# A change to a kernel

A Trainium2 kernel in raw Bass. Each change is traced through the code before it is run; then its result is given, and at the end why.

## The inputs

From the reference program:

~~~python
kernel_name = 'mk_cond_resid_d4_seqx_r2_3bbf1d'
~~~

The reference program's inputs, by name, type and shape:

~~~text
x: float32 [128, 128, 2048]
cond_128: float32 [128, 128]
fside_S_0: float32 [128]
L0_cond_weight: float32 [128, 32, 9]
L0_cond_c_weight: float32 [128, 128]
L1_cond_W0: float32 [128, 128]
L1_cond_b0: float32 [128]
L1_cond_W1: float32 [128, 128]
L1_cond_b1: float32 [128]
L1_cond_W2: float32 [128, 8]
L1_cond_b2: float32 [8]
L1_cond_weight: float32 [8, 128, 128, 1]
L1_cond_bias_k: float32 [8, 128]
L2_cond_weight: float32 [128, 32, 9]
L2_cond_c_weight: float32 [128, 128]
L3_cond_W0: float32 [128, 128]
L3_cond_b0: float32 [128]
L3_cond_W1: float32 [128, 128]
L3_cond_b1: float32 [128]
L3_cond_W2: float32 [128, 8]
L3_cond_b2: float32 [8]
L3_cond_weight: float32 [8, 128, 128, 1]
L3_cond_bias_k: float32 [8, 128]
~~~

## The kernel

This version passes the check below. Parts that the changes do not touch are left out, as marked.

~~~python
from contextlib import ExitStack
import concourse.bass as bass
from concourse import mybir
F32 = mybir.dt.float32
ALU = mybir.AluOpType
ACT = mybir.ActivationFunctionType
AX = mybir.AxisListType
P = 128
GROUPS = 4
CG = P // GROUPS
PH = 4
PAR = 2
BLOCK = PH * PAR
BANK = 512
PB = 2
PRODUCTS = 4
ONLY_EVEN, BOTH, SIGNED, ONLY_ODD = range(PRODUCTS)
PROD_ORDER = (BOTH, SIGNED, ONLY_EVEN, ONLY_ODD)
A, B_HALF = 0, 1
LOWER, UPPER = slice(0, P // 2), slice(P // 2, P)
LEADING, TRAILING = (0, 1), (2, 3)
CONV_SIGNALS = 8
COPIES = 3
def conditioned_layers(nc, x, wide, bias_k, b2, experts, expert_rows, conv_w, out):
    B, C, L = x.shape
    PAIRS = B // PB
    EXPERTS = bias_k.shape[0]
    R = L // BLOCK
    ROW = R + 1
    XROW = L + BLOCK
    T = PB * ROW
    HALF = PH * T + 1
    SLICE = P * P // PH
    SETS = SLICE // BANK
    LEAD = 2
    assert C == P and B == P and PB * R == BANK and PAR * R == BANK and PAIRS > 4
    mix_dram = [nc.dram_tensor(f"mix_dram{m}", (B, P * P), F32).ap() for m in range(2)]
    with ExitStack() as ctx:
        def sb(name, shape, dtype=F32):
            return ctx.enter_context(nc.sbuf_tensor(name, shape, dtype))
        def sem(name):
            return ctx.enter_context(nc.semaphore(name))
# ... lines 43 to 46 left out
        shared = [sb(f"shared{v}", [P, 2, GROUPS, BANK]) for v in range(2)]
# ... lines 48 to 61 left out
        psum = ctx.enter_context(nc.psum_tensor("psum", [P, 2, 4, BANK], F32))
        rows = [diff2[:].rearrange("p n c -> p (n c)")[:, 0:SLICE], outb[:].rearrange("p b l -> p (b l)")]
        staging = y[1][:].rearrange("p j g b r -> p j (g b r)").rearrange("p j (r c) -> p j r c", r=PH)
        late_staging = shared[0][:]
        early = y[0][:].rearrange("p j g b r -> p (j g b r)").rearrange("p (n c) -> p n c", n=4)
        expert_sb = [early[:, m].rearrange("p (k o) -> p k o", k=EXPERTS) for m in range(2)]
        weighted = [early[:, 2 + m].rearrange("p (k o) -> p k o", k=EXPERTS) for m in range(2)]
        centre_taps = [mixw[v][:].rearrange("p b g o -> p (b g o)")[:, 0:BANK].rearrange("p (s c) -> p s c", s=PH)
                       for v in range(2)]
        first_home = [shared[0][:, 0], shared[0][:, 1], shared[1][:, 0], shared[1][:, 1], staging[:, 0], staging[:, 1],
                      shared[1][:, 0], shared[1][:, 1]]
        FIRST_HALF = (A, A, B_HALF, A, B_HALF, A, B_HALF, A)
        ATT_BANK = ((A, 0), (B_HALF, 3))
        wide_at = [0]
        def field(cols):
            wide_at[0] += cols
            return wide_sb[:, wide_at[0] - cols:wide_at[0]]
# ... lines 79 to 90 left out
        rows_loaded = [sem(f"rows_loaded{m}") for m in range(2)]
# ... lines 92 to 103 left out
        bias_pe = sem("bias_pe")
        bias_ready = sem("bias_ready")
        agg_pe = sem("agg_pe")
        first_taken = sem("first_taken")
        first_stored = [sem(f"first_stored{j}") for j in range(SETS)]
        next_taken = [sem(f"next_taken{v}") for v in range(2)]
        agg_stored = [sem(f"agg_stored{v}") for v in range(2)]
        picked = sem("picked")
        x_loaded = sem("x_loaded")
        diff_ready = [sem(f"diff_ready{v}") for v in range(2)]
        conv_done = [sem(f"conv_done{v}") for v in range(2)]
        shared_ready = [sem(f"shared_ready{v}") for v in range(2)]
        sums_taken = [sem(f"sums_taken{v}") for v in range(2)]
        y_ready = [sem(f"y_ready{v}") for v in range(2)]
        mix_loaded = [sem(f"mix_loaded{m}") for m in range(2)]
        mix_done = [sem(f"mix_done{m}") for m in range(2)]
        x2_ready = sem("x2_ready")
        out_ready = sem("out_ready")
        out_stored = [sem(f"out_stored{b}") for b in range(PB)]
        SMALL_LOADS = 16 * 2
        MIX_LOADS = 16 * PH
        def whole(i):
            return isinstance(i, int)
        def pipeline(eng, step):
            step(0)
            step(1)
            with nc.Fori(2, PAIRS - 2, engines=[eng.engine], hint_back_edge=True) as i:
                step(i)
            for i in range(PAIRS - 2, PAIRS + 2):
                step(i)
        def has_front(i):
            return not (whole(i) and i >= PAIRS)
        def has_middle(i):
            return not (whole(i) and not 1 <= i <= PAIRS)
        def has_back(i):
            return not (whole(i) and i < 2)
        def has_next(i):
            return not (whole(i) and i + 1 >= PAIRS)
        def diff_of(v, kind):
            if v == 0:
                return diff0[:, PROD_ORDER.index(kind)]
            return {BOTH: diff2[:, 0], SIGNED: diff2[:, 1], ONLY_EVEN: diff0[:, 0], ONLY_ODD: diff0[:, 1]}[kind]
        block = ctx.enter_context(nc.Block())
        @block.sync
        def _(sp):
            def load_x(n):
                for b in range(PB):
                    sp.dma_start(xin[:, b * XROW + PH:b * XROW + PH + L], x[PB * n + b]).then_inc(x_loaded, 16)
            def load_taps(v):
                for d, into in enumerate((prod_w[v][:, ONLY_EVEN], centre_taps[v], prod_w[v][:, ONLY_ODD])):
                    sp.dma_start(into, conv_w[v][:, d]).then_inc(taps_loaded[v], 16)
            def load_rows(m):
                for k in range(EXPERTS + 1):
                    sp.dma_start(rows[m][k::CG, :], expert_rows[m][k]).then_inc(rows_loaded[m], 16)
            def columns_of(m, j):
                return mix_dram[m].rearrange("b (r c) -> b r c", r=PH)[:, :, j * BANK:(j + 1) * BANK]
            def store_next(sets, source):
                for j in sets:
                    sp.wait_ge(next_taken[j % 2], j // 2 + 1)
                    sp.dma_start(columns_of(1, j), source[:, j % 2]).then_inc(agg_stored[j % 2], 16)
            def load_mix(m, n):
                src = mix_dram[m].rearrange("b (g i o) -> i b g o", g=GROUPS, i=CG)
                for r in range(PH):
                    sp.dma_start(mixw[m][CG * r:CG * (r + 1)], src[:, bass.ds(PB * n, PB)]
                                 ).then_inc(mix_loaded[m], 16)
            load_rows(0)
            sp.wait_ge(par_loaded, 16)
            load_taps(0)
            load_x(0)
            for j in range(SETS):
                sp.wait_ge(first_taken, j + 1)
                sp.dma_start(columns_of(0, j), first_home[j]).then_inc(first_stored[j], 16)
                if j == 3:
                    load_taps(1)
                if j == 6:
                    load_rows(1)
            sp.wait_ge(taps_ready, 1)
            for j in range(SETS):
                sp.wait_ge(first_stored[j], 16)
            load_mix(0, 0)
            sp.wait_ge(diff_ready[0], PRODUCTS)
            load_x(1)
            def step(i):
                if whole(i) and i == 0:
                    store_next((0, 1), staging)
                    sp.wait_ge(mix_done[0], PB)
                    load_mix(0, 1)
                    store_next((2, 3), staging)
                if whole(i) and i == 1:
                    store_next((4, 5), staging)
                    store_next((6, 7), late_staging)
                    for v in range(2):
                        sp.wait_ge(agg_stored[v], 16 * SETS // 2)
                    sp.wait_ge(taps_ready, 2)
                    load_mix(1, 0)
                if has_back(i):
                    for b in range(PB):
                        sp.wait_ge(out_ready, PB * (i - 2) + b + 1)
                        sp.dma_start(out[PB * (i - 2) + b], outb[:, b, :]).then_inc(out_stored[b], 16)
                    if has_middle(i):
                        sp.wait_ge(mix_done[1], PB * (i - 1))
                        load_mix(1, i - 1)
                if not (whole(i) and i + 2 >= PAIRS):
                    sp.wait_ge(diff_ready[0], PRODUCTS * (i + 2))
                    load_x(i + 2)
                if has_next(i) and not (whole(i) and i == 0):
                    sp.wait_ge(mix_done[0], PB * (i + 1))
                    load_mix(0, i + 1)
            pipeline(sp, step)
            for b in range(PB):
                sp.wait_ge(out_stored[b], 16 * PAIRS)
        @block.gpsimd
        def _(pool):
            for b in range(PB):
                pool.memset(xin[:, b * XROW:b * XROW + PH], 0.0)
                e = pool.memset(xin[:, b * XROW + PH + L:(b + 1) * XROW], 0.0)
            e.then_inc(edges_clear, 1)
            pool.memset(x2[:], 0.0).then_inc(x2_clear, 1)
            pool.wait_ge(par_loaded, 16)
            step = [0]
            def done(ins):
                step[0] += 1
                ins.then_inc(taps_step, 1)
                pool.wait_ge(taps_step, step[0])
            for v in range(2):
                middle = centre_taps[v]
                w = prod_w[v]
                pool.wait_ge(taps_loaded[v], 16 * 3)
                for s in range(PH):
                    centre = middle[:, s, CG * s:CG * (s + 1)]
                    pool.tensor_tensor(centre, centre, small_eye, ALU.add)
                done(pool.tensor_tensor(w[:, SIGNED], w[:, ONLY_EVEN], w[:, ONLY_ODD], ALU.add))
                pool.tensor_scalar(middle, middle, 0.5, None, ALU.mult)
                done(pool.tensor_scalar(w[:, SIGNED], w[:, SIGNED], 0.5, None, ALU.mult))
                done(pool.tensor_tensor(w[:, BOTH], w[:, SIGNED], middle, ALU.add))
                pool.tensor_tensor(w[:, SIGNED], middle, w[:, SIGNED], ALU.subtract).then_inc(taps_ready, 1)
        @block.tensor
        def _(pe):
            pe.wait_ge(par_loaded, 16)
            pe.wait_ge(filled, 1)
            for m in range(2):
                pe.matmul(psum[:, A, m, 0:B], par[m]["w0"], emb_sb, start=True, stop=True).then_inc(mlp_pe, 1)
            for v in range(2):
                pe.matmul(psum[:, A, 2 + v, 0:B], ctx_sb[v], emb_sb, start=True, stop=True).then_inc(ctx_pe, 1)
            for m in range(2):
                pe.wait_ge(mlp_act, 1 + m)
                pe.matmul(psum[:, A, m, 0:B], par[m]["w1"], hid[m]["h"][:], start=True, stop=True).then_inc(mlp_pe, 1)
            pe.wait_ge(small_loaded, SMALL_LOADS)
            for m in range(2):
# ... lines 253 to 264 left out
            def bias_through_experts(m):
                pe.wait_ge(experts_loaded[m], 16)
                for n in range(2):
                    mm = pe.matmul(psum[:, B_HALF, 2 * m + n, :], hid[m]["beta"][:],
                                   expert_sb[m][:, PH * n:PH * (n + 1), :], start=True, stop=True)
                mm.then_inc(through_pe, 1)
            def finish_bias(m):
                pe.wait_ge(blended, m + 1)
                into = psum[:, B_HALF, 2 * m, 0:B]
                pe.matmul(into, hid[m]["h"][:], eye_sb, start=True, stop=False)
                pe.matmul(into, eye_sb, hid[m]["beta"][:], start=False, stop=False)
                pe.matmul(into, bias_k_sb[:, m, :], hid[m]["att_t"][0:EXPERTS, :], start=False, stop=True
                          ).then_inc(bias_pe, 1)
            def aggregate(m, j, half):
                for r in range(PH):
                    mm = pe.matmul(psum[:, half, r, :], hid[m]["att_t"][CG * r:CG * r + EXPERTS + 1, :],
                                   rows[m][CG * r:CG * r + EXPERTS + 1, j * BANK:(j + 1) * BANK],
                                   start=True, stop=True)
                mm.then_inc(agg_pe, 1)
            bias_through_experts(0)
            pe.wait_ge(att_t_ready, 1)
            pe.wait_ge(rows_loaded[0], 16 * (EXPERTS + 1))
            aggregate(0, 0, FIRST_HALF[0])
            pe.wait_ge(att_t_ready, 2)
            bias_through_experts(1)
            pe.wait_ge(first_taken, 1)
            aggregate(0, 1, FIRST_HALF[1])
            finish_bias(0)
            finish_bias(1)
            pe.wait_ge(bias_ready, 2)
            aggregate(0, 2, FIRST_HALF[2])
            for j in range(3, SETS):
                pe.wait_ge(first_taken, j - 1)
                aggregate(0, j, FIRST_HALF[j])
            def conv_tile(v, kind, half, s, g, cols, start=False, stop=False):
                at = slice(CG * g, CG * (g + 1))
                moving = diff_of(v, kind).rearrange("p (s b m) -> p s b m", s=PH, b=PB)[at, s, :, 0:R]
                return pe.matmul(psum[cols, half, g, :], prod_w[v][at, kind, s, cols], moving,
                                 start=start, stop=stop, skip_group_check=True)
            def wide_set(v, kind, half, s, groups, start=False, stop=False):
                for g in groups:
                    for cols in (LOWER, UPPER):
                        mm = conv_tile(v, kind, half, s, g, cols, start, stop)
                return mm
            def divided_set(v, s, groups):
                for g in groups:
                    mm = conv_tile(v, ONLY_EVEN, A, s, g, LOWER, stop=s == 1)
                    other = conv_tile(v, ONLY_ODD, B_HALF, s + 2, g, UPPER)
                return mm
            def conv(v, n, a_free, b_free, diffs, late):
                sem_a, count_a = a_free
                pe.wait_ge(taps_ready, v + 1)
                pe.wait_ge(diff_ready[v], diffs[0])
                pe.wait_ge(sem_a, count_a)
                wide_set(v, BOTH, A, 0, LEADING, start=True)
                late()
                wide_set(v, BOTH, A, 1, LEADING)
                wide_set(v, BOTH, A, 0, TRAILING, start=True)
                wide_set(v, BOTH, A, 2, LEADING)
                wide_set(v, BOTH, A, 1, TRAILING)
                wide_set(v, BOTH, A, 3, LEADING).then_inc(conv_done[v], 1)
                wide_set(v, BOTH, A, 2, TRAILING)
                sem_b, count_b = b_free
                pe.wait_ge(diff_ready[v], diffs[1])
                pe.wait_ge(sem_b, count_b)
                wide_set(v, SIGNED, B_HALF, 0, LEADING, start=True)
                wide_set(v, BOTH, A, 3, TRAILING).then_inc(conv_done[v], 1)
                for s in range(1, PH):
                    mm = wide_set(v, SIGNED, B_HALF, s, LEADING)
                    if s == PH - 1:
                        mm.then_inc(conv_done[v], 1)
                    wide_set(v, SIGNED, B_HALF, s - 1, TRAILING, start=s == 1)
                pe.wait_ge(diff_ready[v], diffs[2])
                pe.wait_ge(shared_ready[v], COPIES * n + 1)
                wide_set(v, ONLY_EVEN, A, 3, LEADING)
                wide_set(v, SIGNED, B_HALF, 3, TRAILING).then_inc(conv_done[v], 1)
                wide_set(v, ONLY_EVEN, A, 2, LEADING)
                wide_set(v, ONLY_EVEN, A, 3, TRAILING)
                pe.wait_ge(shared_ready[v], COPIES * n + 2)
                divided_set(v, 0, LEADING)
                wide_set(v, ONLY_EVEN, A, 2, TRAILING)
                divided_set(v, 1, LEADING).then_inc(conv_done[v], 1)
                pe.wait_ge(shared_ready[v], COPIES * n + 3)
                divided_set(v, 0, TRAILING)
                wide_set(v, ONLY_ODD, B_HALF, 0, LEADING)
                divided_set(v, 1, TRAILING).then_inc(conv_done[v], 1)
                wide_set(v, ONLY_ODD, B_HALF, 1, LEADING, stop=True).then_inc(conv_done[v], 1)
                wide_set(v, ONLY_ODD, B_HALF, 0, TRAILING)
            def conv_tail(v):
                wide_set(v, ONLY_ODD, B_HALF, 1, TRAILING, stop=True).then_inc(conv_done[v], 1)
            def mix_set(m, half, b, g, rows_at):
                for r in rows_at:
                    at = slice(CG * r, CG * (r + 1))
                    for cols in (LOWER, UPPER):
                        mm = pe.matmul(psum[cols, half, r, :], mixw[m][at, b, g, cols], y[m][at, :, g, b, :],
                                       start=g == 0, stop=g == GROUPS - 1)
                return mm
            def mix(m, n, a_free, a_free_trailing, b_free, late):
                pe.wait_ge(y_ready[m], 2 * n + 2)
                pe.wait_ge(mix_loaded[m], MIX_LOADS * (n + 1))
                pe.wait_ge(*a_free)
                mix_set(m, A, 0, 0, LEADING)
                late()
                mix_set(m, A, 0, 1, LEADING)
                pe.wait_ge(*a_free_trailing)
                mix_set(m, A, 0, 0, TRAILING)
                for g in range(2, GROUPS):
                    mix_set(m, A, 0, g, LEADING)
                    mix_set(m, A, 0, g - 1, TRAILING)
                pe.wait_ge(*b_free)
                mix_set(m, B_HALF, 1, 0, LEADING)
                mix_set(m, A, 0, GROUPS - 1, TRAILING).then_inc(mix_done[m], 1)
                for g in range(1, GROUPS):
                    mix_set(m, B_HALF, 1, g, LEADING)
                    mix_set(m, B_HALF, 1, g - 1, TRAILING)
            def mix_tail(m):
                mix_set(m, B_HALF, 1, GROUPS - 1, TRAILING).then_inc(mix_done[m], 1)
            def nothing():
                pass
            def front(i):
                if whole(i) and i == 0:
                    conv(0, 0, (first_taken, SETS), (first_taken, SETS - 1), (1, 2, 4), nothing)
                elif whole(i) and i == 1:
                    conv(0, 1, (next_taken[0], 2), (next_taken[1], 2),
                         (PRODUCTS + 1, PRODUCTS + 2, 2 * PRODUCTS), nothing)
                else:
                    conv(0, i, (x2_ready, PB * (i - 1) + 1), (x2_ready, PB * (i - 1) + 2),
                         (PRODUCTS * i + 3, PRODUCTS * i + 4, PRODUCTS * i + 4), lambda: mix_tail(0))
            def last(i):
                n = i - 2
                if has_front(i):
                    mix(1, n, (sums_taken[0], COPIES * i + 1), (sums_taken[0], COPIES * i + 2),
                        (sums_taken[0], COPIES * i + 3), lambda: conv_tail(0))
                elif has_middle(i):
                    mix(1, n, (x2_ready, PB * PAIRS - 1), (x2_ready, PB * PAIRS - 1), (x2_ready, PB * PAIRS),
                        lambda: mix_tail(0))
                else:
                    mix(1, n, (sums_taken[1], COPIES * n + 1), (sums_taken[1], COPIES * n + 2),
                        (sums_taken[1], COPIES * n + 3), nothing)
            def middle(i):
                n = i - 1
                diffs = (PRODUCTS * n + 1, PRODUCTS * n + 2, PRODUCTS * n + 4)
                if has_back(i):
                    conv(1, n, (out_ready, PB * (i - 2) + 1), (out_ready, PB * (i - 2) + 2), diffs,
                         lambda: mix_tail(1))
                else:
                    conv(1, n, (next_taken[0], 3), (next_taken[1], 3), diffs, nothing)
            def first_mix(i):
                if whole(i) and i < 2:
                    mix(0, i, (next_taken[0], 3 * i + 1), (next_taken[0], 3 * i + 1), (next_taken[1], 3 * i + 1),
                        nothing)
                else:
                    mix(0, i, (sums_taken[1], COPIES * (i - 1) + 1), (sums_taken[1], COPIES * (i - 1) + 2),
                        (sums_taken[1], COPIES * (i - 1) + 3), lambda: conv_tail(1))
            def two_more(j, a_free, b_free):
                if j == 0:
                    pe.wait_ge(rows_loaded[1], 16 * (EXPERTS + 1))
                pe.wait_ge(*a_free)
                aggregate(1, j, A)
                pe.wait_ge(*b_free)
                aggregate(1, j + 1, B_HALF)
            def step(i):
                if has_front(i):
                    front(i)
                if whole(i) and i < 2:
                    conv_tail(0)
                    two_more(4 * i, (sums_taken[0], COPIES * i + 2), (sums_taken[0], COPIES * i + 3))
                if has_back(i):
                    last(i)
                if has_middle(i):
                    middle(i)
                if whole(i) and i == PAIRS:
                    conv_tail(1)
                if whole(i) and i == 1:
                    conv_tail(1)
                    two_more(6, (sums_taken[1], 2), (sums_taken[1], 3))
                if has_front(i):
                    first_mix(i)
                if whole(i) and i == 0:
                    mix_tail(0)
                    two_more(2, (x2_ready, 1), (x2_ready, 2))
                if whole(i) and i == PAIRS + 1:
                    mix_tail(1)
            pipeline(pe, step)
        @block.scalar
        def _(act):
# ... lines 451 to 463 left out
            for m in range(2):
                act.wait_ge(max_ready, 1 + m)
                nc.scalar.activation(hid[m]["exp"][:], psum[:, A, 2 + m, 0:EXPERTS], ACT.Exp, bias=hid[m]["nmax"][:],
                                     accum_out=hid[m]["sum"][:]).then_inc(mlp_act, 1)
            for j in range(SETS):
                act.wait_ge(agg_pe, j + 1)
                if j >= 6:
                    act.wait_ge(first_stored[j - 4], 16)
                nc.scalar.copy(first_home[j], psum[:, FIRST_HALF[j], :, :]).then_inc(first_taken, 1)
            def stage_next(j):
                act.wait_ge(agg_pe, SETS + j + 1)
                if j == 6:
                    act.wait_ge(y_ready[0], 4)
                    into = late_staging[:, 0]
                else:
                    act.wait_ge(*((agg_stored[0], 16 * (j // 2)) if j else (first_stored[4], 16)))
                    into = staging[:, 0]
                nc.scalar.copy(into, psum[:, A, :, :]).then_inc(next_taken[0], 1)
            def take_sums(v, n):
                done = CONV_SIGNALS * n
                if not (whole(n) and n == 0):
                    act.wait_ge(y_ready[v], 2 * n)
                elif v == 0:
                    for j in range(2):
                        act.wait_ge(first_stored[j], 16)
                act.wait_ge(conv_done[v], done + 2)
                nc.scalar.copy(shared[v][:, 0], psum[:, A, :, :]).then_inc(shared_ready[v], 1)
                into = y[v][:].rearrange("p j g b m -> p j g (b m)")
                act.wait_ge(conv_done[v], done + 3)
                nc.scalar.copy(shared[v][:, 1, 0:2], psum[:, B_HALF, 0:2, :]).then_inc(shared_ready[v], 1)
                act.wait_ge(conv_done[v], done + 4)
                nc.scalar.copy(shared[v][:, 1, 2:4], psum[:, B_HALF, 2:4, :]).then_inc(shared_ready[v], 1)
                act.wait_ge(conv_done[v], done + 5)
                nc.scalar.copy(into[:, 0, 0:2], psum[:, A, 0:2, :]).then_inc(sums_taken[v], 1)
                act.wait_ge(conv_done[v], done + 6)
                nc.scalar.copy(into[:, 0, 2:4], psum[:, A, 2:4, :]).then_inc(sums_taken[v], 1)
                act.wait_ge(conv_done[v], done + 8)
                nc.scalar.copy(into[:, 1], psum[:, B_HALF, :, :]).then_inc(sums_taken[v], 1)
            def step(i):
                if not (whole(i) and i == 0):
                    if has_middle(i):
                        act.wait_ge(x2_ready, PB * i)
                    else:
                        act.wait_ge(out_ready, PB * (i - 2))
                act.wait_ge(bias_ready, 2)
                nc.scalar.copy(bias_now[:], bias_table[:, bass.ds(PB * i, (LEAD + 1) * PB), :]).then_inc(picked, 1)
                act.wait_ge(picked, i + 1)
                if has_front(i):
                    take_sums(0, i)
                if whole(i) and i <= 1:
                    stage_next(4 * i)
                if has_back(i):
                    n = i - 2
                    for b in range(PB):
                        act.wait_ge(mix_done[1], PB * n + b + 1)
                        if not (whole(i) and i == 2):
                            act.wait_ge(out_stored[b], 16 * n)
                        nc.scalar.activation(
                            outb[:, b, :].rearrange("p (m j r) -> p m j r", j=PAR, r=PH),
                            psum[:, b, :, :].rearrange("p r (j m) -> p m j r", j=PAR), ACT.Identity,
                            bias=bias_now[:, b, 1:2]).then_inc(out_ready, 1)
                if has_middle(i):
                    if whole(i) and i == 1:
                        for j in range(2):
                            act.wait_ge(agg_stored[j], 16 * (SETS // 2 - 1))
                    take_sums(1, i - 1)
                    if whole(i) and i == 1:
                        stage_next(6)
                if has_front(i):
                    if whole(i) and i == 0:
                        act.wait_ge(x2_clear, 1)
                    for b in range(PB):
                        act.wait_ge(mix_done[0], PB * i + b + 1)
                        into = x2[:].rearrange("p (j c) -> p j c", j=PAR)[:, :, 0:PH * T]
                        into = into.rearrange("p j (r b m) -> p j r b m", r=PH, b=PB)[:, :, :, b, 0:R]
                        nc.scalar.activation(into, psum[:, b, :, :].rearrange("p r (j m) -> p j r m", j=PAR),
                                             ACT.Identity, bias=bias_now[:, 2 * PB + b, 0:1]).then_inc(x2_ready, 1)
                if whole(i) and i == 0:
                    stage_next(2)
                if whole(i) and i == 1:
                    for j in range(2):
                        act.wait_ge(agg_stored[j], 16 * SETS // 2)
            pipeline(act, step)
        @block.vector
        def _(dve):
            chain = [0]
            def link(ins):
                chain[0] += 1
                ins.then_inc(dve_step, 1)
                dve.wait_ge(dve_step, chain[0])
            def diff_of_xin(n, kinds):
                dve.wait_ge(x_loaded, 16 * PB * (n + 1))
                eighths = xin[:].rearrange("p (m c) -> p c m", c=BLOCK)
                at = [eighths[:, PH * (q % 2):PH * (q % 2 + 1), q // 2:q // 2 + T - 1] for q in range(4)]
                make_diffs(0, at, kinds, lambda kind: diff_of(0, kind).rearrange(
                    "p (s c) -> p s c", s=PH)[:, :, 0:T - 1])
            def diff_of_x2(n, kinds):
                dve.wait_ge(x2_ready, PB * (n + 1))
                size = PH * T - 1
                at = [x2[:, start:start + size] for start in (HALF - 1, 0, HALF, 1)]
                make_diffs(1, at, kinds, lambda kind: diff_of(1, kind)[:, 0:size])
            def make_diffs(v, at, kinds, into):
                for kind in kinds:
                    in0, in1, op = {ONLY_EVEN: (at[0], at[2], ALU.subtract), BOTH: (at[1], at[2], ALU.add),
                                    SIGNED: (at[2], at[1], ALU.subtract), ONLY_ODD: (at[3], at[1], ALU.subtract)}[kind]
                    nc.vector.tensor_tensor(into(kind), in0, in1, op).then_inc(diff_ready[v], 1)
            nc.vector.memset(ones[:], 1.0).then_inc(filled, 1)
            for m in range(2):
                link(nc.vector.memset(hid[m]["att_t"][:], 1.0))
            nc.vector.memset(bias_table[:, 0:LEAD * PB, :], 0.0)
            link(nc.vector.memset(bias_table[:, LEAD * PB + B:, :], 0.0))
            dve.wait_ge(par_loaded, 16)
            for v in range(2):
                dve.wait_ge(ctx_pe, v + 1)
                nc.vector.tensor_scalar(hid[v]["beta"][:], psum[:, A, 2 + v, 0:B], fside_sb, None, ALU.add
                                        ).then_inc(beta_ready, 1)
            for m in range(2):
                dve.wait_ge(mlp_pe, 5 + m)
                nc.vector.tensor_reduce(hid[m]["nmax"][:], psum[:, A, 2 + m, 0:EXPERTS], AX.X, ALU.max,
                                        negate=True).then_inc(max_ready, 1)
            for m in range(2):
                h = hid[m]
                dve.wait_ge(mlp_act, 5 + m)
                link(nc.vector.reciprocal(h["inv"][:], h["sum"][:]))
                nc.vector.tensor_scalar(h["att"][:], h["exp"][:], h["inv"][:], None, ALU.mult).then_inc(att_ready, 1)
            for m in range(2):
                dve.wait_ge(mlp_pe, 7 + m)
                half, bank = ATT_BANK[m]
                for r in range(PH):
# ... lines 593 to 595 left out
            for m in range(2):
                dve.wait_ge(through_pe, m + 1)
                link(nc.vector.tensor_tensor(
                    weighted[m], psum[:, B_HALF, 2 * m:2 * m + 2, :].rearrange("p n (k o) -> p (n k) o", o=P),
# ... lines 600 to 602 left out
            for m in range(2):
                dve.wait_ge(bias_pe, m + 1)
                nc.vector.tensor_copy(bias_table[:, LEAD * PB:LEAD * PB + B, m], psum[:, B_HALF, 2 * m, 0:B]
                                      ).then_inc(bias_ready, 1)
            dve.wait_ge(edges_clear, 1)
            diff_of_xin(0, (BOTH, SIGNED, ONLY_EVEN, ONLY_ODD))
            def stage_next(j):
                dve.wait_ge(agg_pe, SETS + j + 1)
                if j == 7:
                    into = late_staging[:, 1]
                else:
                    dve.wait_ge(*((agg_stored[1], 16 * (j // 2)) if j > 1 else (first_stored[5], 16)))
                    into = staging[:, 1]
                nc.vector.tensor_copy(into, psum[:, B_HALF, :, :]).then_inc(next_taken[1], 1)
            def outputs(v, n):
                flat = y[v][:].rearrange("p j g b m -> p j (g b m)")
                kept = shared[v][:].rearrange("p j g c -> p j (g c)")
                dve.wait_ge(shared_ready[v], COPIES * n + 3)
                dve.wait_ge(sums_taken[v], COPIES * n + 2)
                nc.vector.tensor_tensor(flat[:, 0], flat[:, 0], kept[:, 1], ALU.subtract).then_inc(y_ready[v], 1)
                dve.wait_ge(sums_taken[v], COPIES * n + 3)
                nc.vector.tensor_tensor(flat[:, 1], flat[:, 1], kept[:, 0], ALU.add).then_inc(y_ready[v], 1)
            def step(i):
                if has_middle(i):
                    diff_of_x2(i - 1, (BOTH, SIGNED))
                    if has_front(i):
                        dve.wait_ge(conv_done[0], CONV_SIGNALS * i + 2)
                    diff_of_x2(i - 1, (ONLY_EVEN,))
                    if has_front(i):
                        dve.wait_ge(conv_done[0], CONV_SIGNALS * i + 4)
                    diff_of_x2(i - 1, (ONLY_ODD,))
                if has_front(i):
                    outputs(0, i)
                if whole(i) and i <= 1:
                    stage_next(4 * i + 1)
                if whole(i) and i == 0:
                    dve.wait_ge(conv_done[0], CONV_SIGNALS)
                    diff_of_xin(1, (BOTH, SIGNED))
                    stage_next(3)
                    diff_of_xin(1, (ONLY_EVEN, ONLY_ODD))
                elif has_next(i):
                    dve.wait_ge(conv_done[0], CONV_SIGNALS * i + 8)
                    diff_of_xin(i + 1, (ONLY_EVEN, ONLY_ODD))
                    if has_middle(i):
                        dve.wait_ge(conv_done[1], CONV_SIGNALS * (i - 1) + 6)
                    diff_of_xin(i + 1, (BOTH,))
                    if whole(i) and i == 1:
                        stage_next(7)
                    if has_middle(i):
                        dve.wait_ge(conv_done[1], CONV_SIGNALS * i)
                    diff_of_xin(i + 1, (SIGNED,))
                if has_middle(i):
                    outputs(1, i - 1)
            pipeline(dve, step)
def kernel(x, cond_128, fside_S_0, L0_cond_weight, L0_cond_c_weight, L1_cond_W0, L1_cond_b0, L1_cond_W1, L1_cond_b1,
# ... lines 658 to 664 left out
    def give(name, a):
        a = np.ascontiguousarray(a)
        arrays[name] = a
        return nc.dram_tensor(name, a.shape, mybir.dt.from_np(a.dtype), kind="ExternalInput").ap()
# ... lines 669 to 681 left out
    def expert_rows(w, eye):
        w = np.asarray(w)[..., 0].transpose(0, 2, 1)
        return np.concatenate([w, eye[None]], axis=0).reshape(w.shape[0] + 1, 4, -1)
    def expert_matrices(w):
        return np.asarray(w)[..., 0].transpose(2, 0, 1)
    def col(a):
        return np.asarray(a).reshape(-1, 1)
# ... lines 689 to 696 left out
    args = {
# ... lines 698 to 706 left out
        "out": nc.dram_tensor("out", x.shape, F32, kind="ExternalOutput").ap(),
# ... lines 708 to 712 left out
~~~

## The check

Each version is built for the chip and then run in the instruction-level simulator with its race detector on. The run must end, and the outputs must be finite and agree with the reference within bounds. A version can fail by a data race, a semaphore race, a deadlock, NaN or inf, wrong values, a read of memory that it has not written, or a refusal by the build. The simulator fills memory that was never written with NaN and refuses most reads of bytes that still belong to an earlier tile. The race detector takes semaphore waits and drains, with what follows from them, as order. Queue order serves between TensorE's matmuls and transposes, except in the row-tile case below; on another engine it does not order a compute instruction's write after an earlier compute instruction's read, whatever the distance. It also counts as data races, when nothing orders them, two engines on one PSUM bank and 32-partition quadrant, reads included; two matmuls from different row tiles of one tiling mode into one bank and quadrant; and two Pool instructions in which different Q7 cores both read or both write the same 16 partitions, the cores being counted from each operand's start partition. A wait on an engine's compute instruction covers its earlier compute instructions. Most reads of SBUF or PSUM bytes last written under another tensor's name are refused, padding included.

## Change 1, to the kernel above

~~~diff
--- before.py
+++ after.py
@@ -62,15 +62,16 @@
         psum = ctx.enter_context(nc.psum_tensor("psum", [P, 2, 4, BANK], F32))
         rows = [diff2[:].rearrange("p n c -> p (n c)")[:, 0:SLICE], outb[:].rearrange("p b l -> p (b l)")]
         staging = y[1][:].rearrange("p j g b r -> p j (g b r)").rearrange("p j (r c) -> p j r c", r=PH)
-        late_staging = shared[0][:]
         early = y[0][:].rearrange("p j g b r -> p (j g b r)").rearrange("p (n c) -> p n c", n=4)
         expert_sb = [early[:, m].rearrange("p (k o) -> p k o", k=EXPERTS) for m in range(2)]
         weighted = [early[:, 2 + m].rearrange("p (k o) -> p k o", k=EXPERTS) for m in range(2)]
         centre_taps = [mixw[v][:].rearrange("p b g o -> p (b g o)")[:, 0:BANK].rearrange("p (s c) -> p s c", s=PH)
                        for v in range(2)]
-        first_home = [shared[0][:, 0], shared[0][:, 1], shared[1][:, 0], shared[1][:, 1], staging[:, 0], staging[:, 1],
-                      shared[1][:, 0], shared[1][:, 1]]
-        FIRST_HALF = (A, A, B_HALF, A, B_HALF, A, B_HALF, A)
+        homes = [shared[0][:, 0], shared[0][:, 1], shared[1][:, 0], shared[1][:, 1],
+                 staging[:, 0], staging[:, 1], early[:, 0:2].rearrange("p n c -> p (n c)"),
+                 early[:, 2:4].rearrange("p n c -> p (n c)")]
+        homes = [h if len(h.shape) == 3 else h.rearrange("p (r c) -> p r c", r=PH) for h in homes]
+        IN_SHARED, IN_Y1, IN_Y0 = (slice(0, 2), slice(2, 4)), slice(4, 6), slice(6, 8)
         ATT_BANK = ((A, 0), (B_HALF, 3))
         wide_at = [0]
         def field(cols):
@@ -104,10 +105,8 @@
         bias_pe = sem("bias_pe")
         bias_ready = sem("bias_ready")
         agg_pe = sem("agg_pe")
-        first_taken = sem("first_taken")
-        first_stored = [sem(f"first_stored{j}") for j in range(SETS)]
-        next_taken = [sem(f"next_taken{v}") for v in range(2)]
-        agg_stored = [sem(f"agg_stored{v}") for v in range(2)]
+        agg_taken = sem("agg_taken")
+        agg_stored = [sem(f"agg_stored{j}") for j in range(2 * SETS)]
         picked = sem("picked")
         x_loaded = sem("x_loaded")
         diff_ready = [sem(f"diff_ready{v}") for v in range(2)]
@@ -122,6 +121,8 @@
         out_stored = [sem(f"out_stored{b}") for b in range(PB)]
         SMALL_LOADS = 16 * 2
         MIX_LOADS = 16 * PH
+        def half_of(j):
+            return A if j < 2 else 1 - j % 2
         def whole(i):
             return isinstance(i, int)
         def pipeline(eng, step):
@@ -157,10 +158,6 @@
                     sp.dma_start(rows[m][k::CG, :], expert_rows[m][k]).then_inc(rows_loaded[m], 16)
             def columns_of(m, j):
                 return mix_dram[m].rearrange("b (r c) -> b r c", r=PH)[:, :, j * BANK:(j + 1) * BANK]
-            def store_next(sets, source):
-                for j in sets:
-                    sp.wait_ge(next_taken[j % 2], j // 2 + 1)
-                    sp.dma_start(columns_of(1, j), source[:, j % 2]).then_inc(agg_stored[j % 2], 16)
             def load_mix(m, n):
                 src = mix_dram[m].rearrange("b (g i o) -> i b g o", g=GROUPS, i=CG)
                 for r in range(PH):
@@ -170,30 +167,25 @@
             sp.wait_ge(par_loaded, 16)
             load_taps(0)
             load_x(0)
-            for j in range(SETS):
-                sp.wait_ge(first_taken, j + 1)
-                sp.dma_start(columns_of(0, j), first_home[j]).then_inc(first_stored[j], 16)
-                if j == 3:
+            for j in range(2 * SETS):
+                m, part = divmod(j, SETS)
+                sp.wait_ge(agg_taken, j + 1)
+                sp.dma_start(columns_of(m, part), homes[part]).then_inc(agg_stored[j], 16)
+                if j == 1:
+                    load_rows(1)
+                if j == 9:
                     load_taps(1)
-                if j == 6:
-                    load_rows(1)
+                if j == 11:
+                    sp.wait_ge(diff_ready[0], PRODUCTS)
+                    load_x(1)
             sp.wait_ge(taps_ready, 1)
             for j in range(SETS):
-                sp.wait_ge(first_stored[j], 16)
+                sp.wait_ge(agg_stored[j], 16)
             load_mix(0, 0)
-            sp.wait_ge(diff_ready[0], PRODUCTS)
-            load_x(1)
             def step(i):
-                if whole(i) and i == 0:
-                    store_next((0, 1), staging)
-                    sp.wait_ge(mix_done[0], PB)
-                    load_mix(0, 1)
-                    store_next((2, 3), staging)
                 if whole(i) and i == 1:
-                    store_next((4, 5), staging)
-                    store_next((6, 7), late_staging)
-                    for v in range(2):
-                        sp.wait_ge(agg_stored[v], 16 * SETS // 2)
+                    for j in range(SETS, 2 * SETS):
+                        sp.wait_ge(agg_stored[j], 16)
                     sp.wait_ge(taps_ready, 2)
                     load_mix(1, 0)
                 if has_back(i):
@@ -206,7 +198,7 @@
                 if not (whole(i) and i + 2 >= PAIRS):
                     sp.wait_ge(diff_ready[0], PRODUCTS * (i + 2))
                     load_x(i + 2)
-                if has_next(i) and not (whole(i) and i == 0):
+                if has_next(i):
                     sp.wait_ge(mix_done[0], PB * (i + 1))
                     load_mix(0, i + 1)
             pipeline(sp, step)
@@ -284,18 +276,20 @@
             bias_through_experts(0)
             pe.wait_ge(att_t_ready, 1)
             pe.wait_ge(rows_loaded[0], 16 * (EXPERTS + 1))
-            aggregate(0, 0, FIRST_HALF[0])
+            aggregate(0, 0, half_of(0))
             pe.wait_ge(att_t_ready, 2)
             bias_through_experts(1)
-            pe.wait_ge(first_taken, 1)
-            aggregate(0, 1, FIRST_HALF[1])
+            pe.wait_ge(agg_taken, 1)
+            aggregate(0, 1, half_of(1))
             finish_bias(0)
             finish_bias(1)
             pe.wait_ge(bias_ready, 2)
-            aggregate(0, 2, FIRST_HALF[2])
-            for j in range(3, SETS):
-                pe.wait_ge(first_taken, j - 1)
-                aggregate(0, j, FIRST_HALF[j])
+            aggregate(0, 2, half_of(2))
+            for j in range(3, 2 * SETS):
+                if j == SETS:
+                    pe.wait_ge(rows_loaded[1], 16 * (EXPERTS + 1))
+                pe.wait_ge(agg_taken, j - 1)
+                aggregate(j // SETS, j % SETS, half_of(j))
             def conv_tile(v, kind, half, s, g, cols, start=False, stop=False):
                 at = slice(CG * g, CG * (g + 1))
                 moving = diff_of(v, kind).rearrange("p (s b m) -> p s b m", s=PH, b=PB)[at, s, :, 0:R]
@@ -383,13 +377,11 @@
                 pass
             def front(i):
                 if whole(i) and i == 0:
-                    conv(0, 0, (first_taken, SETS), (first_taken, SETS - 1), (1, 2, 4), nothing)
-                elif whole(i) and i == 1:
-                    conv(0, 1, (next_taken[0], 2), (next_taken[1], 2),
-                         (PRODUCTS + 1, PRODUCTS + 2, 2 * PRODUCTS), nothing)
+                    conv(0, 0, (agg_taken, 2 * SETS - 1), (agg_taken, 2 * SETS), (1, 2, 4), nothing)
                 else:
                     conv(0, i, (x2_ready, PB * (i - 1) + 1), (x2_ready, PB * (i - 1) + 2),
-                         (PRODUCTS * i + 3, PRODUCTS * i + 4, PRODUCTS * i + 4), lambda: mix_tail(0))
+                         (PRODUCTS * i + (1 if whole(i) and i == 1 else 3),
+                          PRODUCTS * i + (2 if whole(i) and i == 1 else 4), PRODUCTS * i + 4), lambda: mix_tail(0))
             def last(i):
                 n = i - 2
                 if has_front(i):
@@ -408,41 +400,25 @@
                     conv(1, n, (out_ready, PB * (i - 2) + 1), (out_ready, PB * (i - 2) + 2), diffs,
                          lambda: mix_tail(1))
                 else:
-                    conv(1, n, (next_taken[0], 3), (next_taken[1], 3), diffs, nothing)
+                    conv(1, n, (sums_taken[0], COPIES * i + 2), (sums_taken[0], COPIES * i + 3), diffs,
+                         lambda: conv_tail(0))
             def first_mix(i):
-                if whole(i) and i < 2:
-                    mix(0, i, (next_taken[0], 3 * i + 1), (next_taken[0], 3 * i + 1), (next_taken[1], 3 * i + 1),
-                        nothing)
+                if whole(i) and i == 0:
+                    mix(0, 0, (sums_taken[0], 1), (sums_taken[0], 2), (sums_taken[0], COPIES), lambda: conv_tail(0))
                 else:
                     mix(0, i, (sums_taken[1], COPIES * (i - 1) + 1), (sums_taken[1], COPIES * (i - 1) + 2),
                         (sums_taken[1], COPIES * (i - 1) + 3), lambda: conv_tail(1))
-            def two_more(j, a_free, b_free):
-                if j == 0:
-                    pe.wait_ge(rows_loaded[1], 16 * (EXPERTS + 1))
-                pe.wait_ge(*a_free)
-                aggregate(1, j, A)
-                pe.wait_ge(*b_free)
-                aggregate(1, j + 1, B_HALF)
             def step(i):
                 if has_front(i):
                     front(i)
-                if whole(i) and i < 2:
-                    conv_tail(0)
-                    two_more(4 * i, (sums_taken[0], COPIES * i + 2), (sums_taken[0], COPIES * i + 3))
                 if has_back(i):
                     last(i)
                 if has_middle(i):
                     middle(i)
                 if whole(i) and i == PAIRS:
                     conv_tail(1)
-                if whole(i) and i == 1:
-                    conv_tail(1)
-                    two_more(6, (sums_taken[1], 2), (sums_taken[1], 3))
                 if has_front(i):
                     first_mix(i)
-                if whole(i) and i == 0:
-                    mix_tail(0)
-                    two_more(2, (x2_ready, 1), (x2_ready, 2))
                 if whole(i) and i == PAIRS + 1:
                     mix_tail(1)
             pipeline(pe, step)
@@ -465,27 +441,20 @@
                 act.wait_ge(max_ready, 1 + m)
                 nc.scalar.activation(hid[m]["exp"][:], psum[:, A, 2 + m, 0:EXPERTS], ACT.Exp, bias=hid[m]["nmax"][:],
                                      accum_out=hid[m]["sum"][:]).then_inc(mlp_act, 1)
-            for j in range(SETS):
+            for j in range(2 * SETS):
                 act.wait_ge(agg_pe, j + 1)
-                if j >= 6:
-                    act.wait_ge(first_stored[j - 4], 16)
-                nc.scalar.copy(first_home[j], psum[:, FIRST_HALF[j], :, :]).then_inc(first_taken, 1)
-            def stage_next(j):
-                act.wait_ge(agg_pe, SETS + j + 1)
-                if j == 6:
-                    act.wait_ge(y_ready[0], 4)
-                    into = late_staging[:, 0]
-                else:
-                    act.wait_ge(*((agg_stored[0], 16 * (j // 2)) if j else (first_stored[4], 16)))
-                    into = staging[:, 0]
-                nc.scalar.copy(into, psum[:, A, :, :]).then_inc(next_taken[0], 1)
+                if j >= SETS:
+                    act.wait_ge(agg_stored[j - SETS], 16)
+                nc.scalar.copy(homes[j % SETS], psum[:, half_of(j), :, :]).then_inc(agg_taken, 1)
+            def last_stored(which):
+                for j in range(2 * SETS)[SETS:][which]:
+                    act.wait_ge(agg_stored[j], 16)
             def take_sums(v, n):
                 done = CONV_SIGNALS * n
                 if not (whole(n) and n == 0):
                     act.wait_ge(y_ready[v], 2 * n)
-                elif v == 0:
-                    for j in range(2):
-                        act.wait_ge(first_stored[j], 16)
+                else:
+                    last_stored(IN_SHARED[v])
                 act.wait_ge(conv_done[v], done + 2)
                 nc.scalar.copy(shared[v][:, 0], psum[:, A, :, :]).then_inc(shared_ready[v], 1)
                 into = y[v][:].rearrange("p j g b m -> p j g (b m)")
@@ -493,6 +462,8 @@
                 nc.scalar.copy(shared[v][:, 1, 0:2], psum[:, B_HALF, 0:2, :]).then_inc(shared_ready[v], 1)
                 act.wait_ge(conv_done[v], done + 4)
                 nc.scalar.copy(shared[v][:, 1, 2:4], psum[:, B_HALF, 2:4, :]).then_inc(shared_ready[v], 1)
+                if whole(n) and n == 0:
+                    last_stored((IN_Y0, IN_Y1)[v])
                 act.wait_ge(conv_done[v], done + 5)
                 nc.scalar.copy(into[:, 0, 0:2], psum[:, A, 0:2, :]).then_inc(sums_taken[v], 1)
                 act.wait_ge(conv_done[v], done + 6)
@@ -510,8 +481,6 @@
                 act.wait_ge(picked, i + 1)
                 if has_front(i):
                     take_sums(0, i)
-                if whole(i) and i <= 1:
-                    stage_next(4 * i)
                 if has_back(i):
                     n = i - 2
                     for b in range(PB):
@@ -523,12 +492,7 @@
                             psum[:, b, :, :].rearrange("p r (j m) -> p m j r", j=PAR), ACT.Identity,
                             bias=bias_now[:, b, 1:2]).then_inc(out_ready, 1)
                 if has_middle(i):
-                    if whole(i) and i == 1:
-                        for j in range(2):
-                            act.wait_ge(agg_stored[j], 16 * (SETS // 2 - 1))
                     take_sums(1, i - 1)
-                    if whole(i) and i == 1:
-                        stage_next(6)
                 if has_front(i):
                     if whole(i) and i == 0:
                         act.wait_ge(x2_clear, 1)
@@ -538,11 +502,6 @@
                         into = into.rearrange("p j (r b m) -> p j r b m", r=PH, b=PB)[:, :, :, b, 0:R]
                         nc.scalar.activation(into, psum[:, b, :, :].rearrange("p r (j m) -> p j r m", j=PAR),
                                              ACT.Identity, bias=bias_now[:, 2 * PB + b, 0:1]).then_inc(x2_ready, 1)
-                if whole(i) and i == 0:
-                    stage_next(2)
-                if whole(i) and i == 1:
-                    for j in range(2):
-                        act.wait_ge(agg_stored[j], 16 * SETS // 2)
             pipeline(act, step)
         @block.vector
         def _(dve):
@@ -606,14 +565,6 @@
                                       ).then_inc(bias_ready, 1)
             dve.wait_ge(edges_clear, 1)
             diff_of_xin(0, (BOTH, SIGNED, ONLY_EVEN, ONLY_ODD))
-            def stage_next(j):
-                dve.wait_ge(agg_pe, SETS + j + 1)
-                if j == 7:
-                    into = late_staging[:, 1]
-                else:
-                    dve.wait_ge(*((agg_stored[1], 16 * (j // 2)) if j > 1 else (first_stored[5], 16)))
-                    into = staging[:, 1]
-                nc.vector.tensor_copy(into, psum[:, B_HALF, :, :]).then_inc(next_taken[1], 1)
             def outputs(v, n):
                 flat = y[v][:].rearrange("p j g b m -> p j (g b m)")
                 kept = shared[v][:].rearrange("p j g c -> p j (g c)")
@@ -633,21 +584,15 @@
                     diff_of_x2(i - 1, (ONLY_ODD,))
                 if has_front(i):
                     outputs(0, i)
-                if whole(i) and i <= 1:
-                    stage_next(4 * i + 1)
                 if whole(i) and i == 0:
                     dve.wait_ge(conv_done[0], CONV_SIGNALS)
-                    diff_of_xin(1, (BOTH, SIGNED))
-                    stage_next(3)
-                    diff_of_xin(1, (ONLY_EVEN, ONLY_ODD))
+                    diff_of_xin(1, (BOTH, SIGNED, ONLY_EVEN, ONLY_ODD))
                 elif has_next(i):
                     dve.wait_ge(conv_done[0], CONV_SIGNALS * i + 8)
                     diff_of_xin(i + 1, (ONLY_EVEN, ONLY_ODD))
                     if has_middle(i):
                         dve.wait_ge(conv_done[1], CONV_SIGNALS * (i - 1) + 6)
                     diff_of_xin(i + 1, (BOTH,))
-                    if whole(i) and i == 1:
-                        stage_next(7)
                     if has_middle(i):
                         dve.wait_ge(conv_done[1], CONV_SIGNALS * i)
                     diff_of_xin(i + 1, (SIGNED,))
~~~

### Trace

1. The hunks, in order.
 - Homes: `late_staging`, `first_home`, `FIRST_HALF` go. `homes` has 8 entries: shared[0] x2, shared[1] x2, y[1] x2, y[0] x2 (through `early`). `IN_SHARED`, `IN_Y1`, `IN_Y0` are slices.
 - Semaphores: `agg_taken` and 16 `agg_stored[j]` replace `first_taken`, `first_stored`, `next_taken` and the two old `agg_stored`. `half_of(j)` is new.
 - SP: `store_next` goes; one loop of 16 stores, with load_rows(1) at j=1, load_taps(1) at j=9, load_x(1) at j=11. Step 1 waits for stores 8..15; load_mix(0,1) moves to the ordinary place.
 - PE: aggregates 0..15 run up front; `front`, `middle` and `first_mix` get new waits and `late` arguments; `two_more` and the bare conv_tail/mix_tail calls go.
 - ACT: 16 copies up front, `last_stored` in take_sums, `stage_next` removed.
 - DVE: `stage_next` removed, diff_of_xin(1) in one call.

2. Shapes. PB*R = 512 gives R = 256, L = 2048, SLICE = 4096, SETS = 8. y[0] holds 2*4*2*256 = 4096 floats, so `early` is [P,4,1024]. `early[:, 0:2]` flattens to 2048 and splits to [P,4,512], matching psum[:, half] of [P,4,512]. `range(16)[8:][slice(0,2)]` gives 8, 9; IN_Y1 gives 12, 13; IN_Y0 gives 14, 15. All match the homes.

3. Does copy 6 into y[0] overwrite experts or `weighted` still in use? PE runs both bias_through_experts, then waits `bias_ready, 2` before aggregate 2. bias_ready comes from DVE after its work on `weighted`, and a wait covers the engine's earlier instructions. Copy 6 waits agg_pe 7, which follows. Closed for the printed uses.

4. Reuse of homes. Copy 8 waits agg_stored[0] = 16, the full count, and SP issued that store at agg_taken 1. Copy 15 waits agg_stored[7]. Each store has its own semaphore, so no count is shared. rows[1] is outb: load_rows(1) is issued after agg_taken 2 and PE waits for 16*9 before j = 8. SP at j=11 waits diff_ready[0] 4, which depends on load_x(0), edges_clear and the bias chain, not on agg_taken 12; no cycle there. Other aliases of outb would be in omitted lines and are not judged.

5. Halves. `half_of`: j=0,1 give A; j=2 gives 1 = B; j=3 gives A; j=14 gives B; j=15 gives 1 - 1 = 0 = A. Aggregate j waits agg_taken j-1, meaning copies 0..j-2 are done: aggregate 3 (A) needs copy 1 and has it; aggregate 15 waits 14, so copy 13 (A) is done. Closed within the loop.

6. Hand-over to conv(0,0). The call is `conv(0, 0, (agg_taken, 2 * SETS - 1), (agg_taken, 2 * SETS), ...)`, so a_free is 15 and b_free is 16. agg_taken 15 proves copies 0..14. Copy 15 reads `psum[:, half_of(15)]`, all four banks of half A, and raises agg_taken to 16. Does A need 16? Yes, since j=15 lies in A; B holds j=14 and needs only 15. The removed line had (first_taken, 8) for A with j=7 in A and 7 for B, so the two counts are exchanged.

7. Does another wait order copy 15 before `wide_set(v, BOTH, A, 0, LEADING, start=True)`? The earlier waits in conv are taps_ready 1 (Pool, after taps_loaded[0]) and diff_ready[0] 1 (DVE after x_loaded). Neither follows copy 15, nor does any earlier PE wait, the last being agg_taken 14. Copy 15 waits agg_pe 16, which orders aggregate 15 before it and nothing later. So the matmul into A banks 0 and 1, both column halves (all quadrants), is unordered with ACT's read of those banks. The Trainium skill's PSUM page says a TensorE write with a ScalarE read on one bank and quadrant collides and must be guarded by a semaphore. In time both become ready near the end of copy 14, so an actual overlap is also likely.

8. first_mix(0): `mix(0, 0, (sums_taken[0], 1), (sums_taken[0], 2), (sums_taken[0], COPIES), lambda: conv_tail(0))`. mix begins with `pe.wait_ge(y_ready[m], 2 * n + 2)`, here y_ready[0] >= 2, before `late()`. y_ready[0] reaches 2 in outputs(0,0) after sums_taken[0] 3. ACT's third increment waits conv_done[0] 8. Counting conv: BOTH leading 1, BOTH trailing 2, SIGNED 3 and 4, divided sets 5 and 6, ONLY_ODD leading 7; the eighth is in conv_tail(0). That call is the `late` behind the y_ready wait, and the bare conv_tail(0) of step 0 was removed.

9. Can anything else supply the eighth increment at i=0? last(0) and middle(0) do not run, so no. PE waits on DVE, DVE on ACT, ACT on PE: a certain stop. In steady trips conv_tail(0) is in last(i), before first_mix(i), so only trip 0 is affected.

10. Trip 1: middle(1) waits sums_taken[0] 5, which needs conv_done[0] 8+6 = 14, signalled in front(1); late then gives 16, and b_free 6 follows. No cycle there. front(1) waits x2_ready 1 and then calls mix_tail(0), which gives mix_done 2 before x2_ready 2 is needed. Sound in itself.

11. Removed DVE pieces: diff_of_xin(1) waits conv_done[0] 8 and x_loaded 64; load_x(1) was issued at j=11. It sits behind outputs(0,0), so it too stops with step 8.

12. Weighing. Two faults hold on every schedule. The missing order on half A is met at the first convolution matmul, when the upfront copies end. The cycle is met only after conv(0,0) has gone through its whole body, since copy 15 and that matmul must both have run first. A detector that works with semaphore order sees the unordered pair before the simulator runs out of progress. The forecast is a data race on PSUM half A between ACT's copy 15 and PE's first conv set, with the hang behind it as the alternative report.

Verdict before the run: it fails with a data race (chance of passing: 2 in 100).

### Result

The version failed with a data race.

~~~text
PsumBankConflict: PSUM bank conflict (core 0): PE WRITE(psum) and the earlier Activation READ(psum) both use PSUM bank 0, partitions 0-31, and nothing orders them: the earlier instruction is Activation instruction #28 and engine PE is only synchronized with Activation instructions through #27.
Prior Instruction I-2454 : ACT TensorCopy wait:S[agg_stored7]>=16 out=[dt.float32@y0_set+2048:[[4096, 128], [1, 2048]]] in=[dt.float32@psum_set:[[4096, 128], [1, 2048]]]  update:S[agg_taken]++1
Current Instruction I-432 :  PE Matmult wait:S[agg_taken]>=15 out=[dt.float32@psum_set:[[4096, 64], [1, 512]]] in=[dt.float32@diff0_set:[[8224, 32], [257, 2], [1, 256]], dt.float32@prod_w0_set+512:[[2048, 32], [1, 64]]] start_tensor_calc=True stop_tensor_calc=False tile_size=(32, 64) tile_position=(0, 0) 
~~~

## Trying a fix

Steps 6 and 7 found this: the message's PE `Matmult` with `agg_taken` >= 15 leaves Activation instruction #28, copy 15 reading half A, unordered. Steps 8 and 9 found the stop behind it: `conv_tail(0)` must precede the `y_ready` wait in `mix` on trip 0.

~~~diff
--- before.py
+++ after.py
@@ -378,5 +378,5 @@
             def front(i):
                 if whole(i) and i == 0:
-                    conv(0, 0, (agg_taken, 2 * SETS - 1), (agg_taken, 2 * SETS), (1, 2, 4), nothing)
+                    conv(0, 0, (agg_taken, 2 * SETS), (agg_taken, 2 * SETS - 1), (1, 2, 4), nothing)
                 else:
                     conv(0, i, (x2_ready, PB * (i - 1) + 1), (x2_ready, PB * (i - 1) + 2),
@@ -405,5 +405,6 @@
             def first_mix(i):
                 if whole(i) and i == 0:
-                    mix(0, 0, (sums_taken[0], 1), (sums_taken[0], 2), (sums_taken[0], COPIES), lambda: conv_tail(0))
+                    conv_tail(0)
+                    mix(0, 0, (sums_taken[0], 1), (sums_taken[0], 2), (sums_taken[0], COPIES), nothing)
                 else:
                     mix(0, i, (sums_taken[1], COPIES * (i - 1) + 1), (sums_taken[1], COPIES * (i - 1) + 2),
~~~

Waiting for 16 puts copy 15 before the first matmul into half A; half B needs only copy 14, so 15 suffices there. The early `conv_tail(0)` raises `conv_done[0]` to 8, which frees the third sum, both outputs and then the mix. `mix_tail(0)` stays in `front(1)`, where `x2_ready` 1 needs only the first `mix_done`. Trips 1 and 2 trace clean; the risk left is an alias or use in a left-out line. Chance of passing: 90 in 100.

The patched version passed the check.

The pass confirms the two edits together; neither was run alone, the stop was never seen in a run, and the patched version was not run on a chip. The exchanged counts supply the missing order and ask no more of half B than its last copy. The early `conv_tail(0)` removes the cycle. Of the two outputs it frees only the second: the first waits for `shared_ready[0]` 3 and `sums_taken[0]` 2, which `conv_done[0]` 6 already allows. It gives up the interleaving of that tail with the first set of the trip 0 mix. All sixteen sets still run up front.

## Why change 1 failed

The deciding rule is in the check: two engines on one PSUM bank and quadrant need a semaphore order, reads included. Before the change, `(first_taken, SETS)` guarded half A.

A second rule decides the stop: a signal must not stand behind a wait that depends on it. The bare `conv_tail(0)` of step 0 kept this before the change.

A chip would be harmed when the two accesses overlap, and a matmul that lands before copy 15 has read its bytes overwrites that part of set 15; not run.

The trace in hindsight. The forecast was right. Steps 5 to 7 decided it.

Step 1 is false in one point: "the bare conv_tail/mix_tail calls go". `conv_tail(1)` at `i == PAIRS` and `mix_tail(1)` at `i == PAIRS + 1` stay; later steps do not use the slip.

Steps 8 and 9 recount correctly. The failing run stopped before that hang, so no run shows it. The patched version calls `conv_tail(0)` bare before the first mix and passes `nothing`.

Step 4 left possible further uses of `outb` to omitted lines; the pass of the patched version, which keeps the early `load_rows(1)`, shows no conflict there.

To carry over. When a producer loop over alternating PSUM halves is lengthened or its parity changed, recompute for each half which iteration reads it last, and check that the next matmul group's wait count covers that copy. When a call that raises a signal moves into a later callback, check that no wait in front of the callback depends on that signal.
